# Gated delta-rule attention heads combined with a mixture-of-experts layer

A Trainium2 kernel in raw Bass, and a series of changes to it. Each change is traced through the code, then its result is given.

The first block normalises the input, forms router logits and head decays, and writes the decays to `eg_dram`; the second block streams ten expert slices through double-buffered weights. The third block walks 16 key heads: iteration b does the front work of head b + 1 (projections, convolution, norms, decay matrices) and the back work of head b (block inversion, solve, output). The compute engines all step through the same list `ORDER`, while the sync engine moves weights and the 32 by 32 blocks that gpsimd eliminates. Apart from those in `pj`, `pk1` and `pk2`, the third block's matrix results pass through two PSUM rings of two banks each, `ra` and `rv`, filled by the tensor engine and counted by `a_full`, `a_free`, `v_full` and `v_free`. Most other order between engines there comes from cumulative semaphore counts computed from the head number.

## The inputs

The reference program's inputs, by name, type and shape:

~~~text
L0_attn_hidden_states: float32 [4, 256, 256]
L0_attn_w_qkv: float32 [256, 8192]
L0_attn_w_z: float32 [256, 4096]
L0_attn_w_b: float32 [256, 32]
L0_attn_w_a: float32 [256, 32]
L0_attn_w_out: float32 [4096, 256]
L0_attn_conv_w: float32 [8192, 4]
L0_attn_dt_bias: float32 [32]
L0_attn_A_log: float32 [32]
L0_attn_norm_weight: float32 [128]
L0_ffn_router_w: float32 [256, 8]
L0_ffn_w1: float32 [8, 256, 1024]
L0_ffn_w2: float32 [8, 512, 256]
L0_ffn_w_gate: float32 [256, 1024]
L0_ffn_w_up: float32 [256, 1024]
L0_ffn_w_down: float32 [1024, 256]
~~~

## The kernel

This version passes the check below. Parts that the changes do not touch are left out, as marked.

~~~python
from contextlib import ExitStack
import concourse.bass as bass
from concourse import mybir
F32 = mybir.dt.float32
F32R = mybir.dt.float32r
I32 = mybir.dt.int32
U32 = mybir.dt.uint32
ALU = mybir.AluOpType
ACT = mybir.ActivationFunctionType
P = 128
B, S, D = 4, 256, 256
T = B * S
NT = T // P
KD = D // P
HK, HV = 16, 32
REP = HV // HK
E, F = 8, 512
ES = 1024 // F
EA = E + ES
FJ = F // P
KS = 4
NBLK = 2 + 2 * REP
BH = B * REP
NM = BH * 2
C32, C64 = 32, 64
EC = 384
EPS_L2 = 1e-6
EPS_RMS = 1e-6
EPS_LN = 1e-5
LOG1P = 15
def at_least(eng, sem, per_group, group, count):
    value = group * per_group + count
    if isinstance(value, int) and value <= 0:
        return
    eng.wait_ge(sem, value)
def apart(eng, passed):
    eng.sem_inc(passed, 1)
def build(nc, x, w_heads, w_out, w_b, w_a, dt_bias, A_log, norm_w, router_w, w_up, w_down, out):
    n_dram = nc.dram_tensor("n_scratch", (4, 2, REP * B, C32, C32), F32).ap()
    r_dram = nc.dram_tensor("r_scratch", (4, 2 * REP * B, C32, C32), F32).ap()
    eg_dram = nc.dram_tensor("eg_scratch", (HK, REP * B * EC), F32).ap()
    with ExitStack() as ctx:
        def sb(name, shape, dt=F32, where=ctx):
            return where.enter_context(nc.sbuf_tensor(name, shape, dt))
        def sem(name, where=ctx):
            return where.enter_context(nc.semaphore(name))
        passed = sem("waits_passed")
        acc = sb("acc", [P, NT, D])
        xhi = sb("xhi", [P, KD, T], F32R)
# ... lines 50 to 56 left out
        with ExitStack() as c1:
# ... lines 58 to 83 left out
            pT = [c1.enter_context(nc.psum_tensor(f"pT{i}", [P, 512], F32)) for i in range(4)]
            pL = c1.enter_context(nc.psum_tensor("pL", [P, NT, E + HV], F32))
            pA = [c1.enter_context(nc.psum_tensor(f"pA{i}", [HV, 512], F32)) for i in range(2)]
# ... lines 87 to 93 left out
            DVE_XN, ACT_STD = 2 * NT + 4, 1
            ACT_XT, ACT_XHI = ACT_STD + 4, ACT_STD + 8
            with nc.Block() as block:
                @block.sync
                def _(sp):
                    sp.dma_start(xn[:], x.rearrange("b (h p) d -> p (b h) d", p=P)).then_inc(x_in, 16)
                    sp.dma_start(acc[:], x.rearrange("b (h p) d -> p (b h) d", p=P)).then_inc(x_in, 16)
                    sp.dma_start(wrb[:, :, 0:E], router_w.rearrange("(k p) e -> p k e", p=P)).then_inc(small_in, 16)
                    sp.dma_start(wrb[:, :, E:], w_b.rearrange("(k p) e -> p k e", p=P)).then_inc(small_in, 16)
                    sp.dma_start(wa[:], w_a.rearrange("(k p) e -> p k e", p=P)).then_inc(small_in, 16)
                    sp.dma_start(dtb[:], dt_bias.rearrange("(h o) -> h o", o=1)).then_inc(small_in, 16)
                    sp.dma_start(alog[:], A_log.rearrange("(h o) -> h o", o=1)).then_inc(small_in, 16)
                    sp.dma_start(nw[:], norm_w.rearrange("(h o) -> h o", o=1)).then_inc(small_in, 16)
                    sp.wait_ge(eg_out, 1)
                    sp.dma_start(eg_dram.rearrange("g (r n) -> (g r) n", r=REP),
                                 egx[:].rearrange("h b n -> h (b n)")).then_inc(x_in, 16)
                    sp.wait_ge(x_in, 48)
                @block.gpsimd
                def _(gp):
                    gp.memset(ident[:], 0.0).then_inc(pool, 1)
                    gp.memset(start[:], 0.0).then_inc(pool, 1)
                    gp.memset(ones[:], 1.0).then_inc(pool, 1)
                    gp.memset(coef[:, E:EA, :], 1.0).then_inc(pool, 1)
                    gp.iota(iota_i[:], pattern=[[1, E]], base=0, channel_multiplier=0).then_inc(pool, 1)
                    gp.wait_ge(pool, 2)
                    for n, tile in enumerate((ident[:], start[:, 0:P], start[:, S:EC])):
                        gp.affine_select(out=tile, in_=tile, compare_op=ALU.not_equal, fill=1.0, base=0,
                                         pattern=[[-1, P]], channel_multiplier=1).then_inc(pool, 1)
                @block.vector
                def _(v):
# ... lines 124 to 152 left out
                    v.wait_ge(small_in, 96)
                    v.tensor_scalar(nwneg[:], nw[:], -1.0, None, ALU.mult).then_inc(dve, 1)
                    v.tensor_copy(iota_f[:], iota_i[:]).then_inc(dve, 1)
                    done[0] += 2
# ... lines 157 to 191 left out
                N_TOP = DVE_XN + 4 + 2 + 1 + 2 * NT + 2
                N_ABS = N_TOP + 2 + 2
                N_SP = N_ABS + 5 + (LOG1P - 3) // 2 + 4
                @block.scalar
                def _(a):
                    a.wait_ge(dve, 2 * NT + 1)
                    a.activation(rstd[:], rstd[:], ACT.Sqrt).then_inc(act, 1)
                    for n in range(4):
                        a.wait_ge(pe, n + 1)
                        a.copy(xT[:, n // 2, (n % 2) * 512:(n % 2 + 1) * 512], pT[n][:]).then_inc(act, 1)
                    for n in range(4):
                        a.copy(xhi[:, n // 2, (n % 2) * 512:(n % 2 + 1) * 512], pT[n][:]).then_inc(act, 1)
                    a.wait_ge(dve, N_TOP)
                    a.activation(s12[:, 0, :], gap[:], ACT.Sigmoid).then_inc(act, 1)
                    a.activation(s12[:, 1, :], gap[:], ACT.Sigmoid, scale=-1.0).then_inc(act, 1)
                    a.activation(beta[:].rearrange("p g t r -> p t g r"),
                                 pL[:, :, E:].rearrange("p t (g r) -> p t g r", r=REP),
                                 ACT.Sigmoid).then_inc(act, 1)
                    a.wait_ge(small_in, 96)
                    a.activation(nega[:], alog[:], ACT.Exp).then_inc(act, 1)
                    a.wait_ge(dve, N_ABS)
                    a.activation(u[:], u[:], ACT.Exp, scale=-1.0).then_inc(act, 1)
                    a.wait_ge(dve, N_SP)
                    ppv = pp[:].rearrange("h (b s) -> h b s", b=B)
                    a.activation(egx[:, :, 0:S], ppv, ACT.Exp, scale=nega[:]).then_inc(act, 1)
                    a.activation(egx[:, :, S:EC], ppv[:, :, P:S], ACT.Exp, scale=nega[:]).then_inc(act, 1)
                @block.tensor
                def _(te):
                    te.wait_ge(pool, 8)
                    te.wait_ge(dve, DVE_XN)
                    for n in range(4):
                        for t in range(4):
                            ins = te.transpose(pT[n][:, t * P:(t + 1) * P],
                                               xn[:, (n % 2) * 4 + t, (n // 2) * P:(n // 2 + 1) * P], ident[:])
                        ins.then_inc(pe, 1)
                    te.wait_ge(small_in, 96)
                    te.wait_ge(act, ACT_XT)
                    for t in range(NT):
                        for k in range(KD):
                            ins = te.matmul(pL[:, t, :], xT[:, k, t * P:(t + 1) * P], wrb[:, k, :],
                                            start=(k == 0), stop=(k == KD - 1))
                    ins.then_inc(pe, 1)
                    for n in range(2):
                        for k in range(KD):
                            ins = te.matmul(pA[n][:], wa[:, k, :], xT[:, k, n * 512:(n + 1) * 512],
                                            start=(k == 0), stop=(k == KD - 1))
                        ins.then_inc(pe, 1)
        with ExitStack() as c2:
# ... lines 240 to 250 left out
            pG = [c2.enter_context(nc.psum_tensor(f"pG{i}", [P, 512], F32)) for i in range(2)]
            pU = [c2.enter_context(nc.psum_tensor(f"pU{i}", [P, 512], F32)) for i in range(2)]
            pD = [c2.enter_context(nc.psum_tensor(f"pD{i}", [P, 2, D], F32)) for i in range(4)]
# ... lines 254 to 265 left out
            NH = 2 * FJ
            def hslot(j, par):
                return j if j else (0 if par == 0 else FJ)
            with nc.Block() as block:
                @block.sync
                def _(sp):
                    def load(e, par):
                        if not isinstance(e, int):
                            at_least(sp, w_hi, 2, e, -2)
                            apart(sp, passed)
                            at_least(sp, w_lo, 2, e, -2)
                            apart(sp, passed)
                        at_least(sp, w_in, 32, e, 0)
                        sp.dma_start(w1[par][:], w_up[bass.ds(e, 1)].rearrange("o p k f -> p (o k) f")).then_inc(w_in, 16)
                        sp.dma_start(w2[par][:], w_down[bass.ds(e, 1)].rearrange("o p k f -> p (o k) f")).then_inc(w_in, 16)
                    load(0, 0)
                    load(1, 1)
                    with sp.Fori(1, EA // 2) as m:
                        load(m * 2, 0)
                        load(m * 2 + 1, 1)
                @block.gpsimd
                def _(gp):
                    def split(e, par):
                        gp.wait_ge(w_in, e * 32 + 32)
                        at_least(gp, w_hi, 2, e, 2)
                        at_least(gp, down_full, 4, e, -4)
                        gp.tensor_tensor(w1lo[par][:], w1[par][:], w1hi[par][:].bitcast(F32), ALU.subtract).then_inc(w_lo, 1)
                        gp.tensor_tensor(w2lo[par][:], w2[par][:], w2hi[par][:].bitcast(F32), ALU.subtract).then_inc(w_lo, 1)
                    split(0, 0)
                    split(1, 1)
                    with gp.Fori(1, EA // 2) as m:
                        split(m * 2, 0)
                        split(m * 2 + 1, 1)
# ... lines 299 to 373 left out
                def _(te):
                    def up(e, par, n):
                        j, half = n // 2, n % 2
                        if n == 0:
                            te.wait_ge(w_hi, e * 2 + 2)
                            te.wait_ge(w_lo, e * 2 + 2)
                        cols = slice(half * 512, (half + 1) * 512)
                        for bank, f0, full, read in ((pG, 0, gate_full, silu_made), (pU, F, up_full, hidden_made)):
# ... lines 382 to 415 left out
        with ExitStack() as c3:
# ... lines 417 to 421 left out
            eg = sb("eg", [P, REP, B, EC], F32, c3)
            conv = [sb(f"conv{i}", [P, 2, S], F32, c3) for i in range(2)]
            kq = sb("kq", [P, B, 2, S], F32, c3)
            vT = sb("vT", [P, REP, T], F32, c3)
            gated = vT
            sq = sb("sq", [P, BH, S], F32, c3)
            zs = sb("zs", [P, REP, T], F32, c3)
            vn = sb("vn", [P, NM, P], F32, c3)
            se = [sb(f"se{i}", [P, 2, NT], F32, c3) for i in range(2)]
            rk2 = sb("rk2", [P, NT], F32, c3)
            wneg = sb("wneg", [P, NT, REP], F32, c3)
            ssk = sb("ssk", [P, NT], F32, c3)
            half = sb("half", [P, NT], F32, c3)
            decay = [sb(f"decay{i}", [P, EC], F32, c3) for i in range(2)]
            nm = [sb(f"nm{i}", [P, BH, 2, EC], F32, c3) for i in range(2)]
            rb = sb("rb", [4 * NM, C32, C32], F32, c3)
            prod = sb("prod", [4 * NM, 256], F32, c3)
            rc = sb("rc", [P, NM, C32], F32, c3)
            rf = sb("rf", [P, NM, P], F32, c3)
            an = sb("an", [P, NM, P], F32, c3)
            zz = an
            t64 = sb("t64", [C64, NM, C64], F32, c3)
            tc2 = sb("tc2", [P, NM, C32], F32, c3)
            p1 = sb("p1", [P, NM, C32], F32, c3)
            p2 = sb("p2", [C64, NM, C64], F32, c3)
            epsq = sb("epsq", [P, NT], F32, c3)
            f2 = sb("f2", [P, NT, REP], F32, c3)
            fr = sb("fr", [P, NT, REP], F32, c3)
            pj = [c3.enter_context(nc.psum_tensor(f"pj{i}", [P, 2, S], F32)) for i in range(2)]
            pk1 = c3.enter_context(nc.psum_tensor("pk1", [P, 2, S], F32))
            pk2 = c3.enter_context(nc.psum_tensor("pk2", [P, 2, P], F32))
            ra = [c3.enter_context(nc.psum_tensor(f"ra{i}", [P, 512], F32)) for i in range(2)]
            rv = [c3.enter_context(nc.psum_tensor(f"rv{i}", [P, 512], F32)) for i in range(2)]
            head_w_in = sem("head_weights_in", c3)
            w_hi = sem("head_hi_made", c3)
            w_lo = sem("head_lo_made", c3)
            wo_in = sem("w_out_in", c3)
            eg_in = sem("decays_in", c3)
# ... lines 460 to 465 left out
            small = sem("key_scales", c3)
            sk_made = sem("key_norms_made", c3)
            kk_full = sem("kk_full", c3)
            decay_made = sem("decay_made", c3)
            nm_made = sem("nm_made", c3)
            blocks_out_sem = sem("blocks_out", c3)
            r_out = sem("inverse_blocks_out", c3)
            rb_in = sem("blocks_in", c3)
            elim = sem("elimination_step", c3)
            back_in = sem("inverse_blocks_in", c3)
            tt_made = sem("block_transposes_made", c3)
            a_full = sem("ra_full", c3)
            a_free = sem("ra_emptied", c3)
            v_full = sem("rv_full", c3)
            v_free = sem("rv_emptied", c3)
            o_sq = sem("output_squared", c3)
            f_step = sem("norm_factor_step", c3)
            f_root = sem("norm_factor_root", c3)
            acc_step = sem("acc_first_head", c3)
            init = sem("heads_init", c3)
            out_sem = sem("out_written", c3)
            NELIM = 2 * (C32 - 2) + 1
            ORDER = ("P0 TR0 TR1 P1 TR2 TR3 P2 P3 SQ LA1 W P4 LA2 K0 LB1_0 LB1_1 P5 K1 LB2_0 LB2_1 P6 K2 "
                     "U1_0 U1_1 P7 K3 N21_0 N21_1 VX U2_0 U2_1 VT0 VT1 VT2 VT3 O0 O1 O2 O3 P8 P9 SO P10 OUT0 OUT1 P11 "
                     "OUT2 OUT3 OUT4 OUT5 OUT6 OUT7").split()
            RING_A = {"TR": 4, "LA1": 1, "LB1": 2, "U1": 2, "U2": 2, "VT": 4}
            RING_V = {"SQ": 1, "LA2": 1, "LB2": 2, "N21": 2, "O": 4, "SO": 1, "OUT": 8}
            def kind(item):
                return item.split("_")[0] if "_" in item else (item if item in ("LA1", "LA2", "SQ", "SO", "W", "VX") else item.rstrip("0123456789"))
            FRONT = {"P", "SQ", "K", "VT", "VX"}
            AFIRST, VFIRST = RING_A["VT"], RING_V["SQ"]
            APER, VPER = sum(RING_A.values()), sum(RING_V.values())
            class Iteration:
                def __init__(self, b, odd, front=True, back=True, weights=True):
                    self.b, self.odd = b, odd
                    self.items = [i for i in ORDER if (weights if i == "W" else front if kind(i) in FRONT else back)]
                    self.abase = AFIRST + APER * b if back else 0
                    self.vbase = VFIRST + VPER * b if back else 0
                    aodd = (AFIRST + APER * odd) % 2 if back else 0
                    vodd = (VFIRST + VPER * odd) % 2 if back else 0
                    ring_a = [i for i in self.items if kind(i) in RING_A]
                    ring_v = [i for i in self.items if kind(i) in RING_V]
                    self.apos = {i: n for n, i in enumerate(ring_a)}
                    self.vpos = {i: n for n, i in enumerate(ring_v)}
                    self.abank = {i: ra[(aodd + n) % 2] for n, i in enumerate(ring_a)}
                    self.vbank = {i: rv[(vodd + n) % 2] for n, i in enumerate(ring_v)}
                def a(self, item):
                    return self.abase + self.apos[item] + 1
                def v(self, item):
                    return self.vbase + self.vpos[item] + 1
                def a_before(self, item):
                    if isinstance(self.b, int) and self.b <= 0:
                        return AFIRST if self.b == 0 and kind(item) in FRONT else 0
                    return AFIRST + APER * (self.b - 1) + FULL_A[item] + 1
                def v_before(self, item):
                    if isinstance(self.b, int) and self.b <= 0:
                        return VFIRST if self.b == 0 and kind(item) in FRONT else 0
                    return VFIRST + VPER * (self.b - 1) + FULL_V[item] + 1
            FULL_A = {i: n for n, i in enumerate([i for i in ORDER if kind(i) in RING_A])}
            FULL_V = {i: n for n, i in enumerate([i for i in ORDER if kind(i) in RING_V])}
            NG = HK
            def iterations(eng, run):
                run(Iteration(-1, 1, back=False))
                run(Iteration(0, 0))
                with eng.Fori(0, (NG - 4) // 2) as m:
                    run(Iteration(m * 2 + 1, 1))
                    run(Iteration(m * 2 + 2, 0))
                run(Iteration(NG - 3, 1))
                run(Iteration(NG - 2, 0, weights=False))
                run(Iteration(NG - 1, 1, front=False, weights=False))
            def number(item):
                return int(item.split("_")[1]) if "_" in item else int(item[len(kind(item)):])
            def col(half_):
                return slice(half_ * 512, (half_ + 1) * 512)
            block = c3.enter_context(nc.Block())
            @block.sync
            def _(sp):
                def load_weights(n):
                    at_least(sp, w_hi, 1, n, 0)
                    apart(sp, passed)
                    at_least(sp, w_lo, 2, n, 0)
                    sp.dma_start(wraw[:], w_heads[bass.ds(n, 1)].rearrange("o p f -> p (o f)")).then_inc(head_w_in, 16)
                def load_decays(n):
                    at_least(sp, decay_made, 2 * B, n, 0)
                    sp.dma_start(eg[:].rearrange("p r b s -> p (r b s)"),
                                 eg_dram[bass.ds(n, 1), :].rearrange("o n -> (o n)").partition_broadcast(P)).then_inc(eg_in, 16)
                def load_w_out(n, par):
                    if not isinstance(n, int) or n >= 2:
                        sp.wait_ge(v_free, VFIRST + VPER * (n - 1))
                        apart(sp, passed)
                    at_least(sp, wo_in, 16, n, 0)
                    sp.dma_start(wo[par][:], w_out[bass.ds(n, 1)].rearrange("o p r d -> p (o r) d")).then_inc(wo_in, 16)
                def blocks_out(n, par):
                    at_least(sp, nm_made, 16, n, 16)
                    for q in range(4):
                        for c in range(2):
                            sp.dma_start(n_dram[q, c].rearrange("m i c -> i m c"),
                                         nm[par][C32 * q:C32 * (q + 1), :, 0, S * c + C32 * q:S * c + C32 * (q + 1)]
                                         ).then_inc(blocks_out_sem, 16)
                    at_least(sp, blocks_out_sem, 128, n, 128)
                    apart(sp, passed)
                    at_least(sp, r_out, 16, n, 0)
                    sp.dma_start(rb[:], n_dram.rearrange("q h m i c -> (q h m) i c")).then_inc(rb_in, 16)
                def blocks_back(n, it):
                    sp.wait_ge(elim, NELIM * n + NELIM)
                    sp.dma_start(r_dram.rearrange("q m i c -> (q m) i c"), rb[:]).then_inc(r_out, 16)
                    sp.wait_ge(r_out, 16 * n + 16)
                    apart(sp, passed)
                    at_least(sp, a_full, 1, it.a_before("U2_1"), 0)
                    for q in range(4):
                        rows = slice(C32 * q, C32 * (q + 1))
                        src = r_dram[q].rearrange("m i c -> i m c")
                        sp.dma_start(rc[rows, :, :], src).then_inc(back_in, 16)
                        sp.dma_start(rf[rows, :, C32 * q:C32 * (q + 1)], src).then_inc(back_in, 16)
                sp.wait_ge(init, 4)
                load_weights(0)
                load_decays(0)
                load_w_out(0, 0)
                def run(it):
                    b = it.b
                    if "LA1" in it.items:
                        blocks_back(b, it)
                    if "W" in it.items:
                        load_weights(b + 2)
                    if "K3" in it.items:
                        blocks_out(b + 1, 1 - it.odd)
                        if "W" in it.items:
                            load_decays(b + 2)
                        if "LA1" in it.items:
                            load_w_out(b + 1, 1 - it.odd)
                    else:
                        out_v = out.rearrange("b (h p) d -> p (b h) d", p=P)
                        for t in range(0, NT, 4):
                            sp.wait_ge(v_free, it.v(f"OUT{t + 3}"))
                            sp.dma_start(out_v[:, t:t + 4, :], acc[:, t:t + 4, :]).then_inc(out_sem, 16)
                        sp.wait_ge(out_sem, 32)
                iterations(sp, run)
            @block.gpsimd
            def _(gp):
                def split_lo(n, par):
                    gp.wait_ge(head_w_in, 16 * n + 16)
                    at_least(gp, pj_full, 12, n, -12)
                    at_least(gp, conv_step, 24, n, -24)
                    apart(gp, passed)
                    gp.tensor_copy(taps[par][:], wraw[:, KD * NBLK * P:].rearrange("p (c k) -> p c k", k=KS)).then_inc(w_lo, 1)
                    gp.wait_ge(w_hi, n + 1)
                    gp.tensor_tensor(wlo[par][:], wraw[:, 0:KD * NBLK * P].rearrange("p (k f) -> p k f", k=KD),
                                     whi[par][:].bitcast(F32), ALU.subtract).then_inc(w_lo, 1)
                def key_norms(n, par, it):
                    gp.wait_ge(small, 3 * n + 1)
                    at_least(gp, a_free, 1, it.a_before("VT3"), 0)
                    gp.tensor_tensor(ssk[:], se[par][:, 0, :], half[:], ALU.pow).then_inc(sk_made, 1)
                def eliminate(n):
                    gp.wait_ge(rb_in, 16 * n + 16)
                    apart(gp, passed)
                    gp.memset(rb[:].rearrange("p i c -> p (i c)")[:, 0:C32 * C32:C32 + 1], 1.0).then_inc(elim, 1)
                    count = 1
                    for t in range(C32 - 2, 0, -1):
                        w = C32 - 1 - t
                        tmp = prod[:, 0:t * w].rearrange("p (i c) -> p i c", c=w)
                        gp.wait_ge(elim, n * NELIM + count)
                        gp.tensor_tensor(tmp, rb[:, 0:t, t:t + 1].to_broadcast([4 * NM, t, w]),
                                         rb[:, t:t + 1, t + 1:].to_broadcast([4 * NM, t, w]), ALU.mult).then_inc(elim, 1)
                        gp.wait_ge(elim, n * NELIM + count + 1)
                        gp.tensor_tensor(rb[:, 0:t, t + 1:], rb[:, 0:t, t + 1:], tmp, ALU.add).then_inc(elim, 1)
                        count += 2
                gp.memset(rf[:], 0.0).then_inc(init, 1)
                gp.memset(t64[:], 0.0).then_inc(init, 1)
                gp.memset(half[:], 0.5).then_inc(init, 1)
                gp.memset(prod[:], 0.0).then_inc(init, 1)
                gp.wait_ge(init, 4)
                split_lo(0, 0)
                def run(it):
                    for item in it.items:
                        if item == "W":
                            split_lo(it.b + 2, it.odd)
                        elif item == "SQ":
                            key_norms(it.b + 1, 1 - it.odd, it)
                        elif item == "K3":
                            eliminate(it.b + 1)
                iterations(gp, run)
            @block.scalar
            def _(a):
                def split_hi(n, par):
                    a.wait_ge(head_w_in, 16 * n + 16)
                    at_least(a, pj_full, 12, n, -12)
                    a.copy(whi[par][:], wraw[:, 0:KD * NBLK * P].rearrange("p (k f) -> p k f", k=KD)).then_inc(w_hi, 1)
                def tap(n, par, j):
                    a.wait_ge(pj_full, 12 * n + j + 1)
                    if j == 0:
                        a.wait_ge(w_lo, 2 * n + 1)
                    at_least(a, silu_made, 8, n, j - 1)
                    a.activation(conv[j % 2][:], pj[j % 2][:], ACT.Copy,
                                 scale=taps[par][:, j // 2, KS - 1:KS]).then_inc(tap_made, 1)
                def silu(n, it, j):
                    a.wait_ge(conv_step, 24 * n + 3 * (j + 1))
                    if j < 4:
                        at_least(a, kk_full, B, n, 0)
                        a.activation(kq[:, 2 * (j % 2):2 * (j % 2) + 2, j // 2, :], conv[j % 2][:], ACT.Silu).then_inc(silu_made, 1)
                    else:
                        at_least(a, v_full, 1, it.v_before("OUT7"), 0)
                        a.activation(vT[:, j // 2 - 2, col(j % 2)], conv[j % 2][:].rearrange("p b s -> p (b s)"),
                                     ACT.Silu).then_inc(silu_made, 1)
                def gate(n, it, j):
                    a.wait_ge(pj_full, 12 * n + j + 1)
                    if "O3" in it.items:
                        a.wait_ge(v_free, it.v("O3"))
                    a.activation(zs[:, (j - 8) // 2, col(j % 2)], pj[j % 2][:].rearrange("p b s -> p (b s)"),
                                 ACT.Silu).then_inc(z_made, 1)
                def run(it):
                    b, odd, items = it.b, it.odd, it.items
                    n, par = b + 1, 1 - odd
                    for item in items:
                        k = kind(item)
                        if item == "W":
                            split_hi(b + 2, odd)
                        elif k == "P":
                            j = number(item)
                            if j < 8:
                                tap(n, par, j)
                                if j not in (0, 4):
                                    silu(n, it, j - 1)
                            else:
                                gate(n, it, j)
                        elif item == "SQ":
                            silu(n, it, 3)
                            a.wait_ge(silu_made, 8 * n + 4)
                            at_least(a, v_full, 1, it.v_before("SO"), 0)
                            a.activation(sq[:].rearrange("p (b r) s -> p b r s", r=2), kq[:], ACT.Square).then_inc(sq_made, 1)
                        elif item == "VX":
                            silu(n, it, 7)
                        elif k == "TR":
                            i = number(item)
                            a.wait_ge(a_full, it.a(item))
                            a.copy(an[:, 4 * i:4 * i + 4, :].rearrange("p m t -> p (m t)"), it.abank[item][:]).then_inc(a_free, 1)
                        elif item == "LA1":
                            a.wait_ge(a_full, it.a(item))
                            bank = it.abank[item]
                            a.copy(p1[0:C32].rearrange("p m t -> p (m t)"), bank[0:C32, :])
                            a.copy(p1[C64:C64 + C32].rearrange("p m t -> p (m t)"), bank[C64:C64 + C32, :]).then_inc(a_free, 1)
                        elif k == "LB1":
                            i = number(item)
                            a.wait_ge(a_full, it.a(item))
                            a.copy(p2[:, 8 * i:8 * i + 8, :].rearrange("p m t -> p (m t)"), it.abank[item][0:C64, :]).then_inc(a_free, 1)
                        elif k in ("U1", "U2"):
                            i, c = number(item), int(k == "U2")
                            a.wait_ge(a_full, it.a(item))
                            a.copy(zz[:, c * BH + 4 * i:c * BH + 4 * i + 4, :], it.abank[item][:].rearrange("p (m t) -> p m t", t=P)).then_inc(a_free, 1)
                        elif k == "VT":
                            i = number(item)
                            a.wait_ge(a_full, it.a(item))
                            if i == 0:
                                a.wait_ge(sk_made, n + 1)
                            for r in range(REP):
                                for c in range(2):
                                    ins = a.activation(vn[:, c * BH + 2 * i + r, :], it.abank[item][:, (2 * r + c) * P:(2 * r + c + 1) * P],
                                                       ACT.Copy, scale=ssk[:, 2 * i + c:2 * i + c + 1])
                            ins.then_inc(a_free, 1)
                        elif k == "O":
                            i = number(item)
                            a.wait_ge(v_full, it.v(item))
                            a.activation(sq[:, 2 * i:2 * i + 2, :], it.vbank[item][:].rearrange("p (r s) -> p r s", r=2),
                                         ACT.Square).then_inc(o_sq, 1)
                        elif item == "SO":
                            a.wait_ge(v_free, it.v(item))
                            a.activation(fr[:], f2[:], ACT.Sqrt).then_inc(f_root, 1)
                split_hi(0, 0)
                iterations(a, run)
            @block.vector
            def _(v):
# ... lines 736 to 761 left out
                def run(it):
# ... lines 763 to 766 left out
                    for item in items:
# ... lines 768 to 770 left out
                        elif item == "SQ":
# ... lines 772 to 781 left out
                            v.wait_ge(small, 3 * n + 3)
                            v.tensor_scalar(se[par][:, 1, :], se[par][:, 1, :], EPS_RMS * P, None, ALU.mult).then_inc(v_free, 1)
                        elif k == "K":
                            decays(n, par, number(item))
                        elif item == "LA1":
                            v.wait_ge(back_in, 128 * b + 128)
                            v.transpose(t64[0:C32, :, 0:C32], rc[0:C32]).then_inc(tt_made, 1)
                            v.transpose(t64[C32:C64, :, C32:C64], rc[C32:C64]).then_inc(tt_made, 1)
                            v.transpose(tc2[C64:C64 + C32], rc[C64:C64 + C32]).then_inc(tt_made, 1)
                        elif item == "LA2":
                            v.wait_ge(v_full, it.v(item))
                            bank = it.vbank[item][:].rearrange("p (m t) -> p m t", t=C32)
                            v.tensor_copy(rf[0:C32, :, C32:C64], bank[0:C32])
                            v.tensor_copy(t64[C32:C64, :, 0:C32], bank[C32:C64])
                            v.tensor_copy(rf[C64:C64 + C32, :, C64 + C32:P], bank[C64:C64 + C32]).then_inc(v_free, 1)
                        elif k == "LB2":
                            i = number(item)
                            v.wait_ge(v_full, it.v(item))
                            v.tensor_copy(rf[0:C64, 8 * i:8 * i + 8, C64:P],
                                          it.vbank[item][0:C64].rearrange("p (m t) -> p m t", t=C64)).then_inc(v_free, 1)
                        elif k == "N21":
                            i = number(item)
                            v.wait_ge(v_full, it.v(item))
                            part = vn[:, BH + 4 * i:BH + 4 * i + 4, :]
                            v.tensor_tensor(part, it.vbank[item][:].rearrange("p (m t) -> p m t", t=P), part, ALU.add).then_inc(v_free, 1)
                        elif k == "O":
                            i = number(item)
                            if i == 0:
                                v.wait_ge(z_made, 4 * b + 4)
                                if "VT3" in items:
                                    v.wait_ge(a_full, it.a("VT3"))
                            v.wait_ge(o_sq, 4 * b + i + 1)
                            v.scalar_tensor_tensor(out=gated[:, :, i * S:(i + 1) * S],
                                                   in0=it.vbank[item][:].rearrange("p (r s) -> p r s", r=2),
                                                   scalar=nwneg[:, 0:1], in1=zs[:, :, i * S:(i + 1) * S],
                                                   op0=ALU.mult, op1=ALU.mult).then_inc(v_free, 1)
                        elif item == "SO":
                            v.wait_ge(v_full, it.v(item))
                            v.scalar_tensor_tensor(out=f2[:], in0=it.vbank[item][:, 0:NT * REP].rearrange("p (t r) -> p t r", r=REP),
                                                   scalar=1.0 / P, in1=se[odd][:, 1, :].unsqueeze(2).to_broadcast([P, NT, REP]),
                                                   op0=ALU.mult, op1=ALU.add).then_inc(v_free, 1)
                        elif k == "OUT":
                            t = number(item)
# ... lines 825 to 833 left out
                            v.scalar_tensor_tensor(out=acc[:, t, :], in0=bank[:, D:2 * D], scalar=fr[:, t, 1:2], in1=acc[:, t, :],
                                                   op0=ALU.mult, op1=ALU.add).then_inc(v_free, 1)
                iterations(v, run)
            @block.tensor
            def _(te):
                def project(n, par, j):
                    if j == 0:
                        te.wait_ge(w_hi, n + 1)
                        te.wait_ge(w_lo, 2 * n + 2)
                    if j < 2:
                        at_least(te, z_made, 4, n, j - 1)
# ... lines 845 to 855 left out
                def fill_a(it, item, after=None):
                    place = it.apos[item] - 1 if after is None else max(it.apos[item] - 1, it.apos[after] + 1)
                    at_least(te, a_free, 1, it.abase, place)
                    return it.abank[item]
                def fill_v(it, item, after=None):
                    place = it.vpos[item] - 1 if after is None else max(it.vpos[item] - 1, it.vpos[after] + 1)
                    at_least(te, v_free, 1, it.vbase, place)
                    return it.vbank[item]
                def diagonal(par, m):
                    return nm[par][:, m % BH, 0, S * (m // BH):S * (m // BH) + P]
                def run(it):
                    b, odd, items = it.b, it.odd, it.items
                    n, par = b + 1, 1 - odd
                    for item in items:
# ... lines 870 to 896 left out
                        elif k == "TR":
# ... lines 898 to 900 left out
                            for m in range(4 * i, 4 * i + 4):
                                ins = te.transpose(bank[:, m % 4 * P:(m % 4 + 1) * P], diagonal(odd, m), ident[:])
                            ins.then_inc(a_full, 1)
                        elif item == "LA1":
                            te.wait_ge(back_in, 128 * b + 128)
                            bank = fill_a(it, item, "TR3")
                            apart(te, passed)
                            for m in range(NM):
                                for r in (0, C64):
                                    ins = te.matmul(bank[r:r + C32, m * C32:(m + 1) * C32], an[r + C32:r + C64, m, r:r + C32],
                                                    rc[r + C32:r + C64, m, :], start=True, stop=True,
                                                    tile_position=(r + C32, r))
                            ins.then_inc(a_full, 1)
                        elif item == "LA2":
                            te.wait_ge(a_free, it.a("LA1"))
                            te.wait_ge(tt_made, 3 * b + 3)
                            bank = fill_v(it, item)
                            apart(te, passed)
                            for m in range(NM):
                                c = slice(m * C32, (m + 1) * C32)
                                te.matmul(bank[0:C32, c], t64[0:C32, m, 0:C32], p1[0:C32, m, :], start=True, stop=True)
                                te.matmul(bank[C32:C64, c], p1[0:C32, m, :], t64[0:C32, m, 0:C32], start=True, stop=True,
                                          tile_position=(0, C32))
                                ins = te.matmul(bank[C64:C64 + C32, c], tc2[C64:C64 + C32, m, :], p1[C64:C64 + C32, m, :],
                                                start=True, stop=True, tile_position=(C64, C64))
                            ins.then_inc(v_full, 1)
                        elif k == "LB1":
                            i = number(item)
                            te.wait_ge(v_free, it.v("LA2"))
                            bank = fill_a(it, item)
                            apart(te, passed)
                            for m in range(8 * i, 8 * i + 8):
                                ins = te.matmul(bank[0:C64, m % 8 * C64:(m % 8 + 1) * C64], an[C64:P, m, 0:C64],
                                                rf[C64:P, m, C64:P], start=True, stop=True, tile_position=(C64, 0))
                            ins.then_inc(a_full, 1)
                        elif k == "LB2":
                            i = number(item)
                            te.wait_ge(a_free, it.a(f"LB1_{i}"))
                            bank = fill_v(it, item)
                            apart(te, passed)
                            for m in range(8 * i, 8 * i + 8):
                                ins = te.matmul(bank[0:C64, m % 8 * C64:(m % 8 + 1) * C64], t64[:, m, :], p2[:, m, :],
                                                start=True, stop=True)
                            ins.then_inc(v_full, 1)
                        elif k in ("U1", "U2"):
                            i, c = number(item), int(k == "U2")
                            if c == 0:
                                te.wait_ge(v_free, it.v(f"LB2_{i}"))
                            else:
                                te.wait_ge(v_free, it.v(f"N21_{i}"))
                            bank = fill_a(it, item)
                            for q in range(4):
# ... lines 953 to 955 left out
                        elif k == "N21":
# ... lines 957 to 959 left out
                            for q in range(4):
                                s = 4 * i + q
                                ins = te.matmul(bank[:, q * P:(q + 1) * P], nm[odd][:, s, 0, P:S], zz[:, s, :], start=True, stop=True)
                            ins.then_inc(v_full, 1)
                        elif k == "O":
                            i = number(item)
                            te.wait_ge(a_free, it.a("U2_1"))
                            bank = fill_v(it, item)
                            for r in range(REP):
# ... lines 969 to 981 left out
                        elif k == "OUT":
# ... lines 983 to 988 left out
                            ins.then_inc(v_full, 1)
                te.wait_ge(init, 4)
                iterations(te, run)
def kernel(L0_attn_hidden_states, L0_attn_w_qkv, L0_attn_w_z, L0_attn_w_b, L0_attn_w_a, L0_attn_w_out, L0_attn_conv_w,
# ... lines 993 to 1000 left out
    def conv_blocks(w, first, count):
        return np.asarray(w)[first * P:(first + HK * count) * P].reshape(HK, count, P, KS).transpose(0, 2, 1, 3)
# ... lines 1003 to 1020 left out
    args = {name: nc.dram_tensor(name, a.shape, mybir.dt.from_np(a.dtype), kind="ExternalInput").ap()
            for name, a in arrays.items()}
    out = nc.dram_tensor("out", (B, S, D), F32, kind="ExternalOutput").ap()
# ... lines 1024 to 1027 left out
~~~

## The check

Each version is built for the chip and then run in the instruction-level simulator with its race detector on. The run must end, and the outputs must be finite and agree with the reference within bounds. A version can fail by a data race (a PSUM bank conflict among them), a semaphore race, a deadlock, NaN or inf, wrong values, a read of memory that it has not written, or a refusal by the build. The simulator fills memory that was never written with NaN and refuses most reads of bytes that still belong to an earlier tile.

## Change 1, to the kernel above

This one passes the check and is taken as given; a later change starts from it.

~~~diff
--- before.py
+++ after.py
@@ -618,7 +618,7 @@
                 def eliminate(n):
                     gp.wait_ge(rb_in, 16 * n + 16)
                     apart(gp, passed)
-                    gp.memset(rb[:].rearrange("p i c -> p (i c)")[:, 0:C32 * C32:C32 + 1], 1.0).then_inc(elim, 1)
+                    gp.memset(rb.rearrange("p i c -> p (i c)")[:, 0:C32 * C32:C32 + 1], 1.0).then_inc(elim, 1)
                     count = 1
                     for t in range(C32 - 2, 0, -1):
                         w = C32 - 1 - t
~~~

## Change 2, to the kernel above

~~~diff
--- before.py
+++ after.py
@@ -570,14 +570,12 @@
                     sp.wait_ge(elim, NELIM * n + NELIM)
                     sp.dma_start(r_dram.rearrange("q m i c -> (q m) i c"), rb[:]).then_inc(r_out, 16)
                     sp.wait_ge(r_out, 16 * n + 16)
-                    apart(sp, passed)
                     at_least(sp, a_full, 1, it.a_before("U2_1"), 0)
                     for q in range(4):
                         rows = slice(C32 * q, C32 * (q + 1))
                         src = r_dram[q].rearrange("m i c -> i m c")
                         sp.dma_start(rc[rows, :, :], src).then_inc(back_in, 16)
                         sp.dma_start(rf[rows, :, C32 * q:C32 * (q + 1)], src).then_inc(back_in, 16)
-                sp.wait_ge(init, 4)
                 load_weights(0)
                 load_decays(0)
                 load_w_out(0, 0)
~~~

The sync engine no longer waits for `init` before its first loads, and `blocks_back` drops the `apart` between its `r_out` and `a_full` waits. Two things are to be checked: whether the gpsimd memset of `rf` is ordered before the first DMA into `rf` by the remaining waits, and whether both the `r_out` and `a_full` waits hold before the DMAs that read `r_dram`.

`gp.memset(rf[:], 0.0).then_inc(init, 1)` is the first of four memsets that each add 1 to `init`. Gpsimd stops at `gp.wait_ge(init, 4)` before `split_lo(0, 0)` and before any `eliminate`. `blocks_back` opens with `sp.wait_ge(elim, NELIM * n + NELIM)`, and `NELIM` is 2 * 30 + 1 = 61, the increments of one `eliminate`. A count of 61 therefore exists only after the `rf` memset has completed, so every DMA into `rf` follows it. The early loads fill `wraw`, `eg` and `wo[0]`, while the four memsets write `rf`, `t64`, `half` and `prod`.

The one DMA into `r_dram` adds 16 to `r_out`, and `sp.wait_ge(r_out, 16 * n + 16)` asks for all 16. The next line asks `a_full` for 0 at b = 0, where `at_least` returns, and for 4 + 15(b - 1) + 11 = 15b later. The Trainium skill's page "DMA: Bandwidth & Descriptors" places a wait on the issuing sequencer before dispatch. Both waits stand ahead of the eight DMAs; the removed `apart` only ran `eng.sem_inc(passed, 1)`, which tests nothing.

Verdict: it passes the check.

Result: the version passed the check.

## Change 3, on top of change 1

~~~diff
--- before.py
+++ after.py
@@ -425,7 +425,7 @@
             vT = sb("vT", [P, REP, T], F32, c3)
             gated = vT
             sq = sb("sq", [P, BH, S], F32, c3)
-            zs = sb("zs", [P, REP, T], F32, c3)
+            zs = [sb(f"zs{i}", [P, REP, T], F32, c3) for i in range(2)]
             vn = sb("vn", [P, NM, P], F32, c3)
             se = [sb(f"se{i}", [P, 2, NT], F32, c3) for i in range(2)]
             rk2 = sb("rk2", [P, NT], F32, c3)
@@ -434,17 +434,17 @@
             half = sb("half", [P, NT], F32, c3)
             decay = [sb(f"decay{i}", [P, EC], F32, c3) for i in range(2)]
             nm = [sb(f"nm{i}", [P, BH, 2, EC], F32, c3) for i in range(2)]
-            rb = sb("rb", [4 * NM, C32, C32], F32, c3)
-            prod = sb("prod", [4 * NM, 256], F32, c3)
+            halves = [sb(f"halves{i}", [P, NM * C64], F32, c3) for i in range(2)]
+            rb = halves[0][C64:P].rearrange("p (i c) -> p i c", c=C32)
+            p2 = halves[0][0:C64].rearrange("p (m t) -> p m t", t=C64)
+            prod = halves[1][C64:P, 0:256]
+            t64 = halves[1][0:C64].rearrange("p (m t) -> p m t", t=C64)
             rc = sb("rc", [P, NM, C32], F32, c3)
             rf = sb("rf", [P, NM, P], F32, c3)
             an = sb("an", [P, NM, P], F32, c3)
             zz = an
-            t64 = sb("t64", [C64, NM, C64], F32, c3)
             tc2 = sb("tc2", [P, NM, C32], F32, c3)
             p1 = sb("p1", [P, NM, C32], F32, c3)
-            p2 = sb("p2", [C64, NM, C64], F32, c3)
-            epsq = sb("epsq", [P, NT], F32, c3)
             f2 = sb("f2", [P, NT, REP], F32, c3)
             fr = sb("fr", [P, NT, REP], F32, c3)
             pj = [c3.enter_context(nc.psum_tensor(f"pj{i}", [P, 2, S], F32)) for i in range(2)]
@@ -565,10 +565,10 @@
                     at_least(sp, blocks_out_sem, 128, n, 128)
                     apart(sp, passed)
                     at_least(sp, r_out, 16, n, 0)
-                    sp.dma_start(rb[:], n_dram.rearrange("q h m i c -> (q h m) i c")).then_inc(rb_in, 16)
+                    sp.dma_start(rb, n_dram.rearrange("q h m i c -> (q h m) i c")).then_inc(rb_in, 16)
                 def blocks_back(n, it):
                     sp.wait_ge(elim, NELIM * n + NELIM)
-                    sp.dma_start(r_dram.rearrange("q m i c -> (q m) i c"), rb[:]).then_inc(r_out, 16)
+                    sp.dma_start(r_dram.rearrange("q m i c -> (q m) i c"), rb).then_inc(r_out, 16)
                     sp.wait_ge(r_out, 16 * n + 16)
                     apart(sp, passed)
                     at_least(sp, a_full, 1, it.a_before("U2_1"), 0)
@@ -613,10 +613,14 @@
                                      whi[par][:].bitcast(F32), ALU.subtract).then_inc(w_lo, 1)
                 def key_norms(n, par, it):
                     gp.wait_ge(small, 3 * n + 1)
+                    at_least(gp, elim, NELIM, n, 0)
                     at_least(gp, a_free, 1, it.a_before("VT3"), 0)
                     gp.tensor_tensor(ssk[:], se[par][:, 0, :], half[:], ALU.pow).then_inc(sk_made, 1)
-                def eliminate(n):
+                def eliminate(n, it):
                     gp.wait_ge(rb_in, 16 * n + 16)
+                    gp.wait_ge(sk_made, n + 1)
+                    if "W" in it.items:
+                        gp.wait_ge(w_lo, 2 * n + 4)
                     apart(gp, passed)
                     gp.memset(rb.rearrange("p i c -> p (i c)")[:, 0:C32 * C32:C32 + 1], 1.0).then_inc(elim, 1)
                     count = 1
@@ -630,9 +634,10 @@
                         gp.tensor_tensor(rb[:, 0:t, t + 1:], rb[:, 0:t, t + 1:], tmp, ALU.add).then_inc(elim, 1)
                         count += 2
                 gp.memset(rf[:], 0.0).then_inc(init, 1)
-                gp.memset(t64[:], 0.0).then_inc(init, 1)
+                gp.memset(t64, 0.0).then_inc(init, 1)
                 gp.memset(half[:], 0.5).then_inc(init, 1)
-                gp.memset(prod[:], 0.0).then_inc(init, 1)
+                gp.wait_ge(init, 3)
+                gp.memset(prod, 0.0).then_inc(init, 1)
                 gp.wait_ge(init, 4)
                 split_lo(0, 0)
                 def run(it):
@@ -642,7 +647,7 @@
                         elif item == "SQ":
                             key_norms(it.b + 1, 1 - it.odd, it)
                         elif item == "K3":
-                            eliminate(it.b + 1)
+                            eliminate(it.b + 1, it)
                 iterations(gp, run)
             @block.scalar
             def _(a):
@@ -666,11 +671,10 @@
                         at_least(a, v_full, 1, it.v_before("OUT7"), 0)
                         a.activation(vT[:, j // 2 - 2, col(j % 2)], conv[j % 2][:].rearrange("p b s -> p (b s)"),
                                      ACT.Silu).then_inc(silu_made, 1)
-                def gate(n, it, j):
+                def gate(n, par, it, j):
+                    at_least(a, v_free, 1, it.v_before("O3"), 0)
                     a.wait_ge(pj_full, 12 * n + j + 1)
-                    if "O3" in it.items:
-                        a.wait_ge(v_free, it.v("O3"))
-                    a.activation(zs[:, (j - 8) // 2, col(j % 2)], pj[j % 2][:].rearrange("p b s -> p (b s)"),
+                    a.activation(zs[par][:, (j - 8) // 2, col(j % 2)], pj[j % 2][:].rearrange("p b s -> p (b s)"),
                                  ACT.Silu).then_inc(z_made, 1)
                 def run(it):
                     b, odd, items = it.b, it.odd, it.items
@@ -686,7 +690,7 @@
                                 if j not in (0, 4):
                                     silu(n, it, j - 1)
                             else:
-                                gate(n, it, j)
+                                gate(n, par, it, j)
                         elif item == "SQ":
                             silu(n, it, 3)
                             a.wait_ge(silu_made, 8 * n + 4)
@@ -813,7 +817,7 @@
                             v.wait_ge(o_sq, 4 * b + i + 1)
                             v.scalar_tensor_tensor(out=gated[:, :, i * S:(i + 1) * S],
                                                    in0=it.vbank[item][:].rearrange("p (r s) -> p r s", r=2),
-                                                   scalar=nwneg[:, 0:1], in1=zs[:, :, i * S:(i + 1) * S],
+                                                   scalar=nwneg[:, 0:1], in1=zs[odd][:, :, i * S:(i + 1) * S],
                                                    op0=ALU.mult, op1=ALU.mult).then_inc(v_free, 1)
                         elif item == "SO":
                             v.wait_ge(v_full, it.v(item))
~~~

The change doubles `zs`, packs `rb`, `p2`, `prod` and `t64` into two `halves` tensors, removes `epsq`, and adds or moves waits in `key_norms`, `eliminate` and `gate`. Two things are to be checked: whether `v_before("O3")` in `gate` covers the last read of the `zs[par]` being overwritten, and whether the new `sk_made` and `w_lo` waits in `eliminate` can always be met.

In iteration b, `gate` fills `zs[par]` for head b + 1 with par = 1 - odd, while `O0` to `O3` read `zs[odd]`. The buffer refilled was thus last read by `O3` of iteration b - 1. `VFIRST` is 1, `VPER` 19 and `FULL_V["O3"]` 9, so `v_before("O3")` is 1 + 19(b - 1) + 10, the increment posted by that `O3`. At b = -1 and 0 it is 0, and each buffer gets its first fill. The wait covers the last read.

On gpsimd, `SQ`, `W` and `K3` run `key_norms(n)`, `split_lo(n + 1)` and `eliminate(n)` in that order. One `sk_made` per head gives n + 1; two `w_lo` per head over heads 0 to n + 1 give 2n + 4. Both counts come from instructions ahead of `eliminate`, so they are met.

`rb` and `prod` occupy partitions 64 to 127, `p2` and `t64` 0 to 63, with `rb` and `p2` in one tensor and `prod` and `t64` in the other, so no two share a byte. The Trainium skill's "GPSIMD Engine Reference" says consecutive Pool instructions do not order the Q7 cores; `gp.wait_ge(init, 3)` and the `sk_made` and `w_lo` waits let `prod`'s memset and each elimination start after the earlier Pool instructions have completed, and the `elim` wait holds `key_norms` for the elimination before it.

Verdict: it passes the check.

Result: the version passed the check.

## Change 4, on top of change 3

~~~diff
--- before.py
+++ after.py
@@ -485,9 +485,9 @@
             init = sem("heads_init", c3)
             out_sem = sem("out_written", c3)
             NELIM = 2 * (C32 - 2) + 1
-            ORDER = ("P0 TR0 TR1 P1 TR2 TR3 P2 P3 SQ LA1 W P4 LA2 K0 LB1_0 LB1_1 P5 K1 LB2_0 LB2_1 P6 K2 "
-                     "U1_0 U1_1 P7 K3 N21_0 N21_1 VX U2_0 U2_1 VT0 VT1 VT2 VT3 O0 O1 O2 O3 P8 P9 SO P10 OUT0 OUT1 P11 "
-                     "OUT2 OUT3 OUT4 OUT5 OUT6 OUT7").split()
+            ORDER = ("P0 TR0 P1 TR1 P2 TR2 P3 TR3 P4 SQ W K0 P5 K1 LA1 P6 K2 LA2 P7 K3 LB1_0 LB1_1 P8 LB2_0 LB2_1 P9 "
+                     "U1_0 U1_1 VX N21_0 N21_1 P10 U2_0 U2_1 VT0 VT1 P11 VT2 VT3 O0 O1 O2 O3 SO "
+                     "OUT0 OUT1 OUT2 OUT3 OUT4 OUT5 OUT6 OUT7").split()
             RING_A = {"TR": 4, "LA1": 1, "LB1": 2, "U1": 2, "U2": 2, "VT": 4}
             RING_V = {"SQ": 1, "LA2": 1, "LB2": 2, "N21": 2, "O": 4, "SO": 1, "OUT": 8}
             def kind(item):
@@ -565,10 +565,10 @@
                     at_least(sp, blocks_out_sem, 128, n, 128)
                     apart(sp, passed)
                     at_least(sp, r_out, 16, n, 0)
-                    sp.dma_start(rb, n_dram.rearrange("q h m i c -> (q h m) i c")).then_inc(rb_in, 16)
+                    sp.dma_start(rb[:], n_dram.rearrange("q h m i c -> (q h m) i c")).then_inc(rb_in, 16)
                 def blocks_back(n, it):
                     sp.wait_ge(elim, NELIM * n + NELIM)
-                    sp.dma_start(r_dram.rearrange("q m i c -> (q m) i c"), rb).then_inc(r_out, 16)
+                    sp.dma_start(r_dram.rearrange("q m i c -> (q m) i c"), rb[:]).then_inc(r_out, 16)
                     sp.wait_ge(r_out, 16 * n + 16)
                     apart(sp, passed)
                     at_least(sp, a_full, 1, it.a_before("U2_1"), 0)
~~~

The change reorders the items of `ORDER`, moving the gate projections ahead of `O0`, and writes `rb[:]` for `rb` in two DMAs. Two things are to be checked: whether every engine following the new `ORDER` waits only on work that can finish before that wait, and whether `rb[:]`, taken on a view of `halves[0]`, names the same partitions and bytes as `rb`.

Both rings keep their relative order: `TR`, `LA1`, `LB1`, `U1`, `U2`, `VT` in one and `SQ`, `LA2`, `LB2`, `N21`, `O`, `SO`, `OUT` in the other. Every `it.a(...)` and `it.v(...)` number is that of the version it starts from, and gpsimd still meets `SQ`, `W`, `K3` in turn. On the tensor engine `LA1` awaits `TR3`, `LA2` awaits `LA1`, `LB1` awaits `LA2`, `LB2` awaits `LB1`, `U1` awaits `LB2`, `U2` awaits `N21` and `O` awaits `U2_1`, each earlier in `ORDER`. The `back_in` that `LA1` also awaits comes from `blocks_back`, whose `elim` and `a_full` waits name work of iteration b - 1. The vector engine's `O0` awaits `VT3`, also earlier. For `P4`, `tap` asks `silu_made` for 8n + 3, supplied at `P1` to `P3`. `gate` asks for `it.v_before("O3")`, which belongs to iteration b - 1. These waits point backwards and can finish.

`rb` is `halves[0][C64:P].rearrange("p (i c) -> p i c", c=C32)`: partitions 64 to 127, 32 by 32 floats each. `rb[:]` takes the whole first dimension and leaves the other two whole, so it names the same 64 rows. The DRAM sides have 4 * 2 * 8 and 4 * 16 rows, 64 each, so both DMAs move the same bytes.

Verdict: it passes the check.

Result: the version passed the check.

## Change 5, to the kernel above

~~~diff
--- before.py
+++ after.py
@@ -570,17 +570,16 @@
                     sp.wait_ge(elim, NELIM * n + NELIM)
                     sp.dma_start(r_dram.rearrange("q m i c -> (q m) i c"), rb[:]).then_inc(r_out, 16)
                     sp.wait_ge(r_out, 16 * n + 16)
-                    apart(sp, passed)
                     at_least(sp, a_full, 1, it.a_before("U2_1"), 0)
                     for q in range(4):
                         rows = slice(C32 * q, C32 * (q + 1))
                         src = r_dram[q].rearrange("m i c -> i m c")
                         sp.dma_start(rc[rows, :, :], src).then_inc(back_in, 16)
                         sp.dma_start(rf[rows, :, C32 * q:C32 * (q + 1)], src).then_inc(back_in, 16)
-                sp.wait_ge(init, 4)
                 load_weights(0)
                 load_decays(0)
                 load_w_out(0, 0)
+                sp.wait_ge(init, 4)
                 def run(it):
                     b = it.b
                     if "LA1" in it.items:
@@ -606,7 +605,6 @@
                     gp.wait_ge(head_w_in, 16 * n + 16)
                     at_least(gp, pj_full, 12, n, -12)
                     at_least(gp, conv_step, 24, n, -24)
-                    apart(gp, passed)
                     gp.tensor_copy(taps[par][:], wraw[:, KD * NBLK * P:].rearrange("p (c k) -> p c k", k=KS)).then_inc(w_lo, 1)
                     gp.wait_ge(w_hi, n + 1)
                     gp.tensor_tensor(wlo[par][:], wraw[:, 0:KD * NBLK * P].rearrange("p (k f) -> p k f", k=KD),
@@ -617,7 +615,6 @@
                     gp.tensor_tensor(ssk[:], se[par][:, 0, :], half[:], ALU.pow).then_inc(sk_made, 1)
                 def eliminate(n):
                     gp.wait_ge(rb_in, 16 * n + 16)
-                    apart(gp, passed)
                     gp.memset(rb[:].rearrange("p i c -> p (i c)")[:, 0:C32 * C32:C32 + 1], 1.0).then_inc(elim, 1)
                     count = 1
                     for t in range(C32 - 2, 0, -1):
@@ -915,7 +912,6 @@
                             te.wait_ge(a_free, it.a("LA1"))
                             te.wait_ge(tt_made, 3 * b + 3)
                             bank = fill_v(it, item)
-                            apart(te, passed)
                             for m in range(NM):
                                 c = slice(m * C32, (m + 1) * C32)
                                 te.matmul(bank[0:C32, c], t64[0:C32, m, 0:C32], p1[0:C32, m, :], start=True, stop=True)
@@ -928,7 +924,6 @@
                             i = number(item)
                             te.wait_ge(v_free, it.v("LA2"))
                             bank = fill_a(it, item)
-                            apart(te, passed)
                             for m in range(8 * i, 8 * i + 8):
                                 ins = te.matmul(bank[0:C64, m % 8 * C64:(m % 8 + 1) * C64], an[C64:P, m, 0:C64],
                                                 rf[C64:P, m, C64:P], start=True, stop=True, tile_position=(C64, 0))
@@ -937,7 +932,6 @@
                             i = number(item)
                             te.wait_ge(a_free, it.a(f"LB1_{i}"))
                             bank = fill_v(it, item)
-                            apart(te, passed)
                             for m in range(8 * i, 8 * i + 8):
                                 ins = te.matmul(bank[0:C64, m % 8 * C64:(m % 8 + 1) * C64], t64[:, m, :], p2[:, m, :],
                                                 start=True, stop=True)
~~~

The sync engine's `init` wait moves below its first three loads, and six `apart` calls are removed from `blocks_back`, `split_lo`, `eliminate`, `LA2`, `LB1` and `LB2`. Two things are to be checked: whether the three initial loads need nothing that `init` guards, and whether every wait in those six places still holds before the instruction that follows it without a `sem_inc` between.

`load_weights(0)` fills `wraw`, `load_decays(0)` fills `eg` and `load_w_out(0, 0)` fills `wo[0]`. `init` counts four memsets, of `rf`, `t64`, `half` and `prod`. The source `eg_dram` was written by the sync engine's own DMA in the first block and awaited there by `sp.wait_ge(x_in, 48)`, three DMAs of 16. The loads need nothing that `init` guards. The moved wait still precedes `iterations(sp, run)`, so `blocks_back` first writes `rf` after its memset.

`apart` is `eng.sem_inc(passed, 1)`: it adds to a counter and tests nothing. In `blocks_back` the `r_out` and `a_full` waits both precede the DMAs, and the Trainium skill's page "DMA: Bandwidth & Descriptors" places waits on the issuing sequencer before dispatch. `split_lo` keeps `head_w_in`, `pj_full` and `conv_step` ahead of its copy; `eliminate` keeps `rb_in` at 16n + 16. `LA2` keeps `a_free` at 15b + 9, `tt_made` at 3b + 3 and the `v_free` of `fill_v`. `LB1` keeps `v_free` at 19b + 3 (19b + 2 in the last iteration, which has no `SQ`) and the `a_free` of `fill_a`; `LB2` keeps both rings' waits. Each wait blocks its engine's stream by itself, so all still hold.

Verdict: it passes the check.

Result: the version passed the check.

## Change 6, to the kernel above

~~~diff
--- before.py
+++ after.py
@@ -485,9 +485,9 @@
             init = sem("heads_init", c3)
             out_sem = sem("out_written", c3)
             NELIM = 2 * (C32 - 2) + 1
-            ORDER = ("P0 TR0 TR1 P1 TR2 TR3 P2 P3 SQ LA1 W P4 LA2 K0 LB1_0 LB1_1 P5 K1 LB2_0 LB2_1 P6 K2 "
-                     "U1_0 U1_1 P7 K3 N21_0 N21_1 VX U2_0 U2_1 VT0 VT1 VT2 VT3 O0 O1 O2 O3 P8 P9 SO P10 OUT0 OUT1 P11 "
-                     "OUT2 OUT3 OUT4 OUT5 OUT6 OUT7").split()
+            ORDER = ("P0 TR0 P1 TR1 P2 TR2 P3 TR3 P4 SQ W K0 P5 K1 LA1 P6 K2 LA2 P7 K3 LB1_0 LB1_1 P8 LB2_0 LB2_1 P9 "
+                     "U1_0 U1_1 VX N21_0 N21_1 P10 U2_0 U2_1 VT0 VT1 P11 VT2 VT3 O0 O1 O2 O3 SO "
+                     "OUT0 OUT1 OUT2 OUT3 OUT4 OUT5 OUT6 OUT7").split()
             RING_A = {"TR": 4, "LA1": 1, "LB1": 2, "U1": 2, "U2": 2, "VT": 4}
             RING_V = {"SQ": 1, "LA2": 1, "LB2": 2, "N21": 2, "O": 4, "SO": 1, "OUT": 8}
             def kind(item):
~~~

The change reorders the items of `ORDER`, placing `P4` before `SQ` and all four gate projections before `O0`, with a single `zs` buffer. Two things are to be checked: whether `tap` for `P4` reuses `conv[0]` only after `silu` has read it, and whether the `v_free` wait for `it.v("O3")` in `gate` can be met at the new places of `P8` to `P11`.

`tap` at j = 4 asks `silu_made` for 8n + 3. `silu` 0, 1 and 2 are issued at `P1`, `P2` and `P3`, ahead of `P4`, and the third reads `conv[0]`. That buffer is reused after its reader, so the first place holds.

`Iteration(0, 0)` is the first with `O3` among its items. There `P8` makes the scalar engine run `a.wait_ge(v_free, it.v("O3"))`, a count of 1 + 9 + 1 = 11. At that point `v_free` can reach 5: the two `SQ` items, `LA2`, `LB2_0` and `LB2_1`. `a_free` stands at 11: four `VT`, four `TR`, `LA1` and two `LB1`.

The sixth `v_free` comes from the vector engine's `N21_0`, which waits for `v_full` = 6. The tensor engine's `N21_0` posts that, multiplying `zz[:, s, :]`, which the scalar engine's `U1_0` copy fills with the twelfth `a_free`; `fill_a` for `U2_0` asks 4 + 8 = 12 as well. `U1_0` stands behind `P8` in the scalar stream. Scalar waits for vector, vector for tensor and tensor for scalar, so none of these counts moves again. `O3` itself also needs `o_sq` = 4 from scalar items behind `P8`.

Verdict: it deadlocks.

Result: the version deadlocked.

~~~text
DeadlockException: Deadlock detected!
simulate(): machine quiescent with 8 timeline(s) still parked — deadlock:
  Core 0: PE waits for ACT, ACT waits for DVE, DVE waits for PE.
  The program has branches, so an instruction said to be still to come may never run.
  Core 0: PE is stuck at I-6269 (EventSemaphore, just before kernel.py:962): ra_emptied (Sem143) is 11 and must be >= 12. ACT I-3725 (TensorCopy, kernel.py:713) would add 1, but comes 3 instructions after I-3720, where ACT is stuck; 78 more instructions would add to it.
  Core 0: ACT is stuck at I-3720 (Activation, kernel.py:673): rv_emptied (Sem145) is 5 and must be >= 11. DVE I-4763 (TensorTensor, kernel.py:806) would add 1, but DVE is stuck at it; 108 more instructions would add to it.
[cut]
~~~
